# A change to a kernel

A Trainium2 kernel in raw Bass. Each change is traced through the code before it is run; then its result is given, and at the end why.

## The inputs

From the reference program:

~~~python
kernel_name = 'mk_seq_postln_d1_jaxref_r4_0bc02e'
~~~

The reference program's inputs, by name, type and shape:

~~~text
L0_attn_x: float32 [2, 2048, 256]
L0_attn_Wq: float32 [1024, 256]
L0_attn_Wk: float32 [1024, 256]
L0_attn_Wv: float32 [1024, 256]
L0_attn_Wo: float32 [256, 1024]
L0_attn_Wg: float32 [16, 256]
L0_attn_Wb: float32 [16, 256]
L0_attn_cq_w: float32 [1024, 1, 4]
L0_attn_cq_b: float32 [1024]
L0_attn_ck_w: float32 [1024, 1, 4]
L0_attn_ck_b: float32 [1024]
L0_attn_cv_w: float32 [1024, 1, 4]
L0_attn_cv_b: float32 [1024]
L0_ffn_gate_w: float32 [64, 256]
L0_ffn_gate_b: float32 [64]
L0_ffn_w1: float32 [64, 176, 256]
L0_ffn_w2: float32 [64, 256, 176]
L0_ffn_w3: float32 [64, 176, 256]
L0_ffn_ws1: float32 [352, 256]
L0_ffn_ws2: float32 [256, 352]
L0_ffn_ws3: float32 [352, 256]
~~~

## The kernel

This version passes the check below. Parts that the changes do not touch are left out, as marked.

~~~python
from contextlib import ExitStack
import concourse.bass as bass
from concourse import mybir
F32 = mybir.dt.float32
I32 = mybir.dt.int32
ALU = mybir.AluOpType
ACT = mybir.ActivationFunctionType
AX = mybir.AxisListType
NB, T, D = 2, 2048, 256
H, HD = 16, 64
NPAIR = H // 2
NTOK = NB * T
NTILE = NTOK // 128
C = 64
TAPS = 4
SPAN = 256
NSPAN = T // SPAN
NM = NSPAN * NPAIR
NG = NM // 2
SUB = 16
LANE = SUB * C + SUB
UNIT = C // SUB * LANE
REGION = 32 * UNIT
WCOLS = 2 * 3 * 128 + (TAPS + 1) * C
E, K, CAP, I = 64, 6, 128, 176
SI = 2 * I
NSLOT = E * CAP
# ... lines 28 to 35 stand in the diff
    return bass.AP(t, first * row + offset, [[row, count], *[list(d) for d in dims]])
def half(i):
    return (64 * i, 64)
class Memory:
    pass
def gates_phase(nc, a, s):
    sem = s.sem
    with ExitStack() as own:
        def sb(name, cols):
            return own.enter_context(nc.sbuf_tensor(f"gates_{name}", [128, cols], F32))
        def bank(name, banks=1):
            return own.enter_context(nc.psum_tensor(f"gates_{name}", [128, 512 * banks], F32))
        xs = sb("xs", NSPAN * 1024)
        wg = sb("wg", 64)
        z, za, ze = sb("z", 1024), sb("za", 1024), sb("ze", 1024)
        rows, erows = sb("rows", 512), sb("erows", 4 * 130)
        zero = sb("zero", (128 + NTOK) * D // 512)
        ROWS = (128 + NTOK) * D // 128
# ... lines 54 to 60 stand in the diff
        block = own.enter_context(nc.Block())
        @block.sync
        def _(sp):
            sp.dma_start(wg[:, :], a["wg"]).then_inc(w_in, 16)
            for j in range(NSPAN):
                sp.dma_start(xs[:, j * 1024:j * 1024 + 1024], a["xt"][j, :, :]).then_inc(x_in[j], 16)
# ... lines 67 to 72 stand in the diff
                             zero[:, 0:2 * REGION // 128]).then_inc(cleared, 16)
            for part in range(4):
                sp.dma_start(bass.AP(s.acc[1], part * ROWS // 4, [[ROWS, 128], [1, ROWS // 4]]),
# ... lines 76 to 85 stand in the diff
                for hf in range(2):
                    sp.dma_start(bass.AP(s.eg_rows, k * 16 * 1040 + hf * 260, [[520, 32], [65, 4], [1, 65]]),
                                 view(erows, k * 130 + hf * 65, (1, 65))).then_inc(rows_out, 16)
            sp.wait_ge(rows_out, 256)
            sp.wait_ge(cleared, 128)
        @block.tensor
        def _(pe):
            pe.wait_ge(w_in, 16)
            for j in range(NSPAN):
                pe.wait_ge(x_in[j], 16)
                for b in range(NB):
                    for c in range(4):
                        for ch in range(2):
                            for sh in range(2):
                                mm = pe.matmul(view(p_z, b * 512 + (j * 4 + c) * 16, (1, 16), parts=half(sh)),
                                               view(xs, j * 1024 + ch * 512 + b * 256 + c * C, (1, C)),
                                               view(wg, ch * 32 + (sh ^ b) * 16, (1, 16)), start=ch == 0, stop=ch == 1)
                mm.then_inc(logits, 1)
            pe.wait_ge(const_in, 32)
            pe.wait_ge(dve, 7)
            pe.matmul(p_cum[:, :], s.const[:, C_INCL:C_INCL + 128], g, start=True, stop=True).then_inc(sums, 1)
            pe.matmul(p_suf[:, :], s.const[:, C_SUF:C_SUF + 128], g, start=True, stop=True).then_inc(sums, 1)
            for b, blocks in ((0, C_SAME), (1, C_SWAP)):
                pe.matmul(view(p_end, b * 256, (4, NM), (1, 4)), s.const[:, blocks:blocks + 128],
                          view(z, b * 4, (8, NM), (1, 4)), start=True, stop=True).then_inc(sums, 1)
            pe.wait_ge(dve, 8)
            for k in range(4):
                pe.transpose(p_row[:, k * 128:k * 128 + 128], za[:, k * 128:k * 128 + 128],
                             s.const[:, C_ID:C_ID + 128]).then_inc(sums, 1)
        @block.vector
        def _(ve):
# ... lines 117 to 122 left out
            ve.tensor_scalar(za[:, :], z[:, :], -1.0, None, ALU.mult).then_inc(dve, 1)
            ve.wait_ge(dve, 5)
            ve.tensor_tensor(za[:, :], za[:, :], z[:, :], ALU.max).then_inc(dve, 1)
            ve.wait_ge(act, 2)
# ... lines 127 to 134 stand in the diff
            ve.wait_ge(sums, 8)
            ve.tensor_copy(rows[:, :], p_row[:, :]).then_inc(dve, 1)
        @block.scalar
        def _(ac):
            ac.wait_ge(dve, 6)
            ac.activation(ze[:, :], za[:, :], ACT.Exp, scale=-1.0).then_inc(act, 1)
            ac.wait_ge(act, 1)
# ... lines 142 to 154 stand in the diff
            po.memset(zero[:, :], 0.0).then_inc(pool, 1)
            po.memset(s.state[:, :], 0.0).then_inc(pool, 1)
            po.memset(s.carry[:, :], 0.0).then_inc(pool, 1)
            po.memset(s.half_power[:, :], 0.5).then_inc(pool, 1)
# ... lines 159 to 164 stand in the diff
        def sb(name, cols):
            return own.enter_context(nc.sbuf_tensor(f"delta_{name}", [128, cols], F32))
        def two(name, cols):
            return [sb(f"{name}{i}", cols) for i in range(2)]
        def bank(name, banks=1):
            return own.enter_context(nc.psum_tensor(f"delta_{name}", [128, 512 * banks], F32))
        def both(name):
# ... lines 172 to 183 stand in the diff
        xt_in, w_in, r_in, eg_in, kk_out = both("xt_in"), both("w_in"), both("r_in"), both("eg_in"), both("kk_out")
# ... lines 185 to 190 stand in the diff
            sem(f"d_{n}") for n in ("squared", "kv_out", "rt_out", "u_out", "o_done", "xit_out"))
        conv_k, conv_q, gated, masked, norms, recip = (
# ... lines 193 to 200 stand in the diff
        def ring(m):
            return m % 8 * 1024
        def is_macro(m):
            return 0 <= m < NM
        def inverse_macro(t):
            return t - 5
        def chain_step(t, part):
            group, c = (t - 7) // 2, (t - 7) % 2 * 2 + part
            return (group, c) if 0 <= group < NG else None
# ... lines 210 to 212 left out
        @block.sync
        def _(sp):
            def load_rows(m):
# ... lines 216 to 224 stand in the diff
                    sp.wait_ge(gated, m - 1)
                for h in range(2):
                    sp.dma_start(view(eg[e], 0, (260, 2), (1, 260), parts=half(h)),
                                 bass.AP(s.eg_rows, m * 1040 + h * 260,
# ... lines 229 to 239 left out
            def store_kk(m):
# ... lines 241 to 244 left out
                for sh in range(2):
                    sp.dma_start(bass.AP(s.n_scratch[group % 2], (m % 2 * 16 + sh * 8) * UNIT, [[C, C], [UNIT, 8], [1, C]]),
                                 view(kkq, ring(m), (C, 8), (1, C), parts=half(sh))).then_inc(kk_out[group % 2], 16)
            def load_blocks(group):
# ... lines 249 to 251 left out
                sp.dma_start(view(kb, 0, (SUB, SUB), (1, SUB)),
                             bass.AP(s.n_scratch[group % 2], 0, [[LANE, 128], [C, SUB], [1, SUB]])).then_inc(kb_in, 16)
# ... lines 254 to 273 left out
            def store_o(group):
                src, at = o[group % 2], first_pair(group) * 128 * NTOK + group * 2 // NPAIR * SPAN
# ... lines 276 to 278 left out
                for sh in range(2):
                    sp.dma_start(bass.AP(s.ot, at + (sh ^ 1) * 64 * NTOK + T, [[NTOK, 64], [128 * NTOK, 2], [1, SPAN]]),
                                 view(src, 512, (SPAN, 2), (1, SPAN), parts=half(sh))).then_inc(o_out[group % 2], 16)
# ... lines 282 to 285 left out
            for t in range(SLOTS):
# ... lines 287 to 302 left out
                if t % 2 == 0 and 0 <= (t - 4) // 2 < NG:
                    store_inverse((t - 4) // 2)
                    load_inverse(t - 4)
            store_o(NG - 1)
            for i in range(2):
                sp.wait_ge(o_out[i], 48 * NG // 2)
        @block.tensor
# ... lines 310 to 317 stand in the diff
                    if m >= 1:
                        pe.wait_ge(tap_q, m)
                    pe.wait_ge(w_in[e], 16 * (m // 2 + 1))
                    if m % NPAIR == 0:
                        pe.wait_ge(xt_in[m // 8 % 2], 16 * (m // 16 + 1))
                for ch in range(2):
                    mm = pe.matmul(p_j[:, :], w[e][:, (ch * 3 + n) * 128:(ch * 3 + n) * 128 + 128],
                                   xt[m // 8 % 2][:, ch * 512:ch * 512 + 512], start=ch == 0, stop=ch == 1)
                mm.then_inc(done, 1)
            def turn(m):
# ... lines 328 to 330 left out
                pe.wait_ge(conv_k, 3 * m + 3)
# ... lines 332 to 337 left out
                pe.wait_ge(carried, m + 1)
                for c in range(4):
                    for tap in range(TAPS + 1):
                        for b, h in QUADS:
                            token = view(hist[e], 518 + b * 259 + c * C + tap, (1, C), parts=half(h))
                            if tap == TAPS:
                                token = view(const, C_ONES, (1, C), parts=half(h))
                            mm = pe.matmul(view(p_xy, b * 512 + 256 + c * C, (1, C), parts=half(h ^ b)), token,
# ... lines 346 to 351 stand in the diff
                pe.wait_ge(kv_out, m + 1)
                for c in range(4):
                    for b, h in QUADS:
                        at = b * 256 + c * C
                        mm = pe.matmul(view(p_xy, b * 512 + c * 128, (1, 128), parts=half(h ^ b)),
# ... lines 357 to 384 stand in the diff
                    pe.wait_ge(s_out, n)
                if c == 0:
                    pe.wait_ge(gated, group * 2 + 2)
                for q in range(2):
                    for b, h in QUADS:
                        mm = pe.matmul(view(p_c, b * 512 + q * C, (1, C), parts=half(h ^ b)),
                                       view(kqg, ring(group * 2 + q) + b * 256 + c * C, (1, C), parts=half(h)),
                                       view(state, ((pair + q) * 2 + b) * C, (1, C), parts=half(h)), start=True, stop=True)
                mm.then_inc(ks, 1)
# ... lines 394 to 397 left out
                for q in range(2):
                    for b, h in QUADS:
                        mm = pe.matmul(view(p_d, b * 512 + q * 256 + c * C, (1, C), parts=half(h ^ b)),
                                  view(state, ((pair + q) * 2 + b) * C, (1, C), parts=half(h)),
                                  view(kqg, ring(group * 2 + q) + 512 + b * 256 + c * C, (1, C), parts=half(h)),
                                  start=c == 0 and q == 0, stop=False, skip_group_check=True)
                mm.then_inc(qs, 1)
            def chain_solve(group, c):
                n = group * 4 + c
# ... lines 407 to 412 stand in the diff
                            mm = pe.matmul(view(p_c, b * 512 + 128 + q * C, (1, C), parts=half(sh)),
                                           view(kkq, ring(group * 2 + q) + b * 256 + c * C, (1, C), parts=half(sh)),
                                           view(r, (b * 2 + q) * C, (1, C), parts=half(sh)), start=True, stop=True)
                mm.then_inc(tr, 1)
            def chain_update(group, c):
                n = group * 4 + c
                pe.wait_ge(u_out, n + 1)
                if c == 0:
                    pe.wait_ge(kp_out, group * 2 + 2)
                for q in range(2):
                    for b, h in QUADS:
                        mm = pe.matmul(view(p_c, b * 512 + 256 + q * C, (1, C), parts=half(h)),
                                       view(kpv, ring(group * 2 + q) + b * 256 + c * C, (1, C), parts=half(h ^ b)),
                                       view(u, (b * 2 + q) * C, (1, C), parts=half(h ^ b)), start=True, stop=True)
                mm.then_inc(ds, 1)
# ... lines 428 to 430 left out
                for q in range(2):
                    for b in range(NB):
                        for sh in range(2):
                            mm = pe.matmul(view(p_d, b * 512 + q * 256 + c * C, (1, C), parts=half(sh)),
# ... lines 435 to 437 left out
                mm.then_inc(pu, 1)
            for t in range(SLOTS):
                m, before, mi = t, t - 1, inverse_macro(t)
# ... lines 441 to 443 left out
                if is_macro(m):
# ... lines 445 to 447 left out
                if is_macro(mi):
                    inverse_r(mi)
                if one:
# ... lines 451 to 456 stand in the diff
                    chain_state(*two_)
                if is_macro(m):
                    project(m, 1, proj_v)
                if two_:
                    chain_solve(*two_)
                if is_macro(mi):
                    inverse_ry1(mi)
# ... lines 464 to 472 left out
        def _(ve):
            def conv(m, i, tapped, done):
                e = m % 2
                out = view(kq[e], i * 512, (256, 2), (1, 256))
                for tap in (2, 1, 0):
                    if tap == 2:
                        ve.wait_ge(tapped, m + 1)
                        ve.wait_ge(carried, m + 1)
                    else:
                        ve.wait_ge(done, 3 * m + 2 - tap)
                    column = (m % NPAIR * 2 + i) * (TAPS + 1) + tap
                    ve.scalar_tensor_tensor(out, view(hist[e], i * 2 * 518 + tap, (259, 2), (1, 256)),
                                            cw[:, column:column + 1], out, ALU.mult, ALU.add).then_inc(done, 1)
            def gate(m):
                e = m % 2
                ve.wait_ge(eg_in[e], 32 * (m // 2 + 1))
                ve.wait_ge(conv_k, 3 * m + 3)
# ... lines 490 to 492 left out
                ve.tensor_tensor(view(kqg, ring(m), (512, 2), (C, 8), (1, C)), view(kq[e], 0, (512, 2), (C, 8), (1, C)),
                                 view(eg[e], 0, (1, 2), (C + 1, 8), (1, C)), ALU.mult).then_inc(gated, 1)
            def lengths(m):
                ve.wait_ge(squared, m + 1)
                if m >= 1:
                    ve.wait_ge(small, m)
                ve.tensor_reduce(n2[:, :], view(sq, 0, (C, 8), (1, C)), AX.X, ALU.add).then_inc(norms, 1)
            def inverse_lengths(m):
                ve.wait_ge(clipped, m + 1)
                ve.reciprocal(rn[:, :], n2[:, :]).then_inc(recip, 1)
            def mask(m):
                e = m % 2
                ve.wait_ge(prods, m + 1)
                ve.wait_ge(weighted, m + 1)
                if m >= 8:
                    ve.wait_ge(pu, (m // 2 - 3) * 4)
                ve.tensor_tensor(view(kkq, ring(m), (C, 8), (512, 2), (1, C)), view(p_xy, 0, (128, 8), (C, 2), (1, C)),
                                 view(ex[e], 0, (C + 1, 8), (1, 2), (1, C)), ALU.mult).then_inc(masked, 1)
            def substitute(group, rows):
                for row in rows:
                    i, left, at = row + 1, SUB - 1 - row, group * 30 + row * 2
                    if row == 0:
                        ve.wait_ge(kb_in, 16 * (group + 1))
                        ve.wait_ge(xi_set, group + 1)
                    else:
                        ve.wait_ge(subst, at)
                    ve.tensor_tensor(view(outer, 0, (left, i), (1, left)), view(xi, row, (SUB, i), (0, left)),
                                     view(kb, row * SUB + row + 1, (0, i), (1, left)), ALU.mult).then_inc(subst, 1)
# ... lines 521 to 529 stand in the diff
                if c == 0:
                    ve.wait_ge(vp_out, group * 2 + 2)
                ve.tensor_tensor(view(r, 0, (128, 2), (C, 2), (1, C)),
                                 view(kpv, ring(group * 2) + 512 + c * C, (256, 2), (1024, 2), (1, C)),
                                 view(p_c, 0, (512, 2), (C, 2), (1, C)), ALU.subtract).then_inc(r_out, 1)
            def update(group, c):
                n = group * 4 + c
                ve.wait_ge(ds, n + 1)
                ve.wait_ge(sd_out, n + 1)
                ve.tensor_tensor(view(state, first_pair(group) * 128, (C, 2), (128, 2), (1, C)),
                                 view(sd, 0, (128, 2), (C, 2), (1, C)),
                                 view(p_c, 256, (512, 2), (C, 2), (1, C)), ALU.add).then_inc(s_out, 1)
            for t in range(SLOTS):
# ... lines 543 to 576 stand in the diff
        def _(ac):
            def history(m, n, projected, done):
                e = m % 2
                ac.wait_ge(projected, m + 1)
                if n == 0 and m >= 2:
                    ac.wait_ge(conv_k, 3 * (m - 1))
                    ac.wait_ge(saved, m - 1)
# ... lines 584 to 588 left out
                if done is not None:
                    op.then_inc(done, 1)
            def last_tap(m, i, done):
# ... lines 592 to 594 left out
                    ac.wait_ge(gated, m - 1)
                ac.activation(kq[e][:, i * 512:i * 512 + 512], p_j[:, :], ACT.Identity, bias=cw[:, column + 4:column + 5],
# ... lines 597 to 606 stand in the diff
                    ac.wait_ge(norms, m)
                ac.activation(view(sq, 0, (256, 2), (1, 256)), view(p_xy, 0, (512, 2), (1, 256)), ACT.Square).then_inc(squared, 1)
                if m >= 8:
                    ac.wait_ge(ds, (m // 2 - 3) * 4)
                ac.activation(view(kpv, ring(m), (256, 2), (512, 2), (1, 256)),
# ... lines 612 to 618 stand in the diff
            def turn_inverse(group):
                ac.wait_ge(subst, 30 * (group + 1))
                if group >= 1:
                    ac.wait_ge(x_out[(group - 1) % 2], 32 * ((group - 1) // 2 + 1))
                ac.activation(view(xit, 0, (SUB, SUB), (1, SUB)), view(xi, 0, (1, SUB), (SUB, SUB)), ACT.Copy).then_inc(xit_out, 1)
            def output(group):
# ... lines 625 to 627 left out
                ac.activation(view(o[group % 2], 0, (512, 2), (1, 512)), view(p_d, 0, (512, 2), (1, 512)), ACT.Copy,
                              scale=HD ** -0.5).then_inc(o_done, 1)
# ... lines 630 to 637 stand in the diff
                    solved(*one)
                if is_macro(m):
                    last_tap(m, 0, tap_k)
                if is_macro(mi):
# ... lines 642 to 647 stand in the diff
                    history(m, 1, proj_v, hist_v)
                if two_:
# ... lines 650 to 652 left out
                if is_macro(m):
# ... lines 654 to 656 left out
        def _(po):
            def carry_in(m):
# ... lines 659 to 662 left out
                if m >= NPAIR:
                    po.wait_ge(saved, m - NPAIR + 1)
                po.tensor_copy(view(hist[e], 0, (259, 6), (1, 3)),
                               view(carry, m % NPAIR * 18, (3, 6), (1, 3))).then_inc(carried, 1)
            def carry_out(m):
                po.wait_ge(tap_q, m + 1)
# ... lines 669 to 688 stand in the diff
            def factors(m):
                po.wait_ge(recip, m + 1)
                po.tensor_tensor(bp[:, :], s.beta[:, m * 8:m * 8 + 8], rn[:, :], ALU.mult).then_inc(clipped_bp, 1)
                po.tensor_tensor(fk[:, :], s.kd[:, m * 8:m * 8 + 8], rn[:, :], ALU.mult).then_inc(clipped_bp, 1)
            def weight(m):
                e = m % 2
                po.wait_ge(exped, m + 1)
                po.wait_ge(clipped_bp, 2 * m + 1)
                po.tensor_tensor(view(ex[e], 1, (C + 1, 8), (1, C)), view(ex[e], 1, (C + 1, 8), (1, C)),
                                 view(bp, 0, (1, 8), (0, C)), ALU.mult).then_inc(weighted, 1)
            def scale_keys(m):
                po.wait_ge(kv_out, m + 1)
                po.wait_ge(clipped_bp, 2 * m + 2)
                po.tensor_tensor(view(kpv, ring(m), (C, 8), (1, C)), view(kpv, ring(m), (C, 8), (1, C)),
                                 view(fk, 0, (1, 8), (0, C)), ALU.mult).then_inc(kp_out, 1)
            def scale_values(m):
                po.tensor_tensor(root[:, :], n2[:, :], view(s.half_power, 0, (0, 8)), ALU.pow).then_inc(small, 1)
                po.wait_ge(small, m + 1)
                po.tensor_tensor(view(kpv, ring(m) + 512, (C, 8), (1, C)), view(kpv, ring(m) + 512, (C, 8), (1, C)),
                                 view(root, 0, (1, 8), (0, C)), ALU.mult).then_inc(vp_out, 1)
            def decay_state(group, c):
# ... lines 710 to 712 left out
                po.tensor_tensor(view(sd, 0, (128, 2), (C, 2), (1, C)),
                                 view(state, first_pair(group) * 128, (C, 2), (128, 2), (1, C)),
                                 view(s.eg_end, group * 16 + c, (4, 2), (8, 2), (0, C)), ALU.mult).then_inc(sd_out, 1)
            clipped_bp = sem("d_factors")
            for t in range(SLOTS):
                m, before, mi = t, t - 1, inverse_macro(t)
# ... lines 719 to 723 left out
                if is_macro(mi):
                    off_diagonal(mi)
                if is_macro(before):
                    carry_out(before)
                if t % 2 and 0 <= (t - 3) // 2 < NG:
                    group = (t - 3) // 2
# ... lines 730 to 737 stand in the diff
                    clip(before)
                    factors(before)
                    weight(before)
                    scale_keys(before)
                    scale_values(before)
def expert_weights(sp, a, s, e):
    at = e % s.ahead
    sp.dma_start(s.w13[:, at * 704:at * 704 + 704], a["w13"][e, :, :]).then_inc(s.w13_in[at], 16)
    sp.dma_start(s.w2[0:88, at * 512:at * 512 + 512], a["w2"][e, :, :]).then_inc(s.w2_in[at], 16)
def mix_phase(nc, a, s):
    sem = s.sem
    with ExitStack() as own:
        def sb(name, cols, dt=F32):
            return own.enter_context(nc.sbuf_tensor(f"mix_{name}", [128, cols], dt))
# ... lines 752 to 759 left out
        ot, xr, y1, x1t, xz = some(2, "ot", 2048), some(2, "xr", D), some(2, "y1", D), some(2, "x1t", D), some(2, "xz", D)
# ... lines 761 to 768 left out
        wo_in, weights_in, preset = sem("m_wo_in"), sem("m_weights_in"), sem("m_preset")
# ... lines 770 to 773 left out
        y1_out, st_out, mv_out, negmax_out, rsum_out, score_out, biased_out, m8_out, m6_out, rep_out, mask_out = (
            sem(f"m_{n}") for n in ("y1_out", "st_out", "mv_out", "negmax_out", "rsum_out", "score_out", "biased_out",
                                    "m8_out", "m6_out", "rep_out", "mask_out"))
# ... lines 777 to 835 left out
        def _(pe):
            def project(i):
# ... lines 838 to 842 left out
                for p in range(NPAIR):
                    mm = pe.matmul(p_y[i % 2][:, 0:D], ot[i // 2 % 2][:, p * 256 + i % 2 * 128:p * 256 + i % 2 * 128 + 128],
                                   wo[:, p * D:p * D + D], start=p == 0, stop=p == NPAIR - 1)
                mm.then_inc(y_done, 1)
            def route(i):
# ... lines 848 to 852 left out
                for ch in range(2):
                    mm = pe.matmul(p_g[:, 0:E], x1t[i % 2][:, ch * 128:ch * 128 + 128], gw[:, ch * E:ch * E + E],
# ... lines 855 to 864 left out
            def shared_up(i):
                for wt, dst, free, done in ((ws1, p_h1, silu, up1), (ws3, p_h3, h_out, up3)):
                    if i >= 1:
                        pe.wait_ge(free, i)
                    for piece in range(3):
                        for ch in range(2):
                            mm = pe.matmul(dst[:, piece * 128:piece * 128 + 128],
# ... lines 872 to 874 left out
            def shared_down(i):
# ... lines 876 to 878 left out
                for piece in range(3):
                    mm = pe.matmul(p_z[:, 0:D], ht[:, piece * 128:piece * 128 + 128], ws2[:, piece * D:piece * D + D],
                                   start=piece == 0, stop=piece == 2)
                mm.then_inc(down, 1)
            def turn(i):
# ... lines 884 to 886 left out
                for ch in range(2):
                    mm = pe.transpose(p_t[:, ch * 128:ch * 128 + 128], x1[i % 4][:, ch * 128:ch * 128 + 128], ident)
# ... lines 889 to 1041 left out
def expert_phase(nc, a, s):
    sem = s.sem
    with ExitStack() as own:
        def sb(name, cols, dt=F32):
            return own.enter_context(nc.sbuf_tensor(f"expert_{name}", [128, cols], dt))
# ... lines 1047 to 1058 left out
        HALF = I // 2
# ... lines 1060 to 1069 left out
        def _(po):
# ... lines 1071 to 1076 left out
            def add(e):
# ... lines 1078 to 1092 left out
        def _(pe):
            def turn(e):
# ... lines 1095 to 1097 left out
                for ch in range(2):
                    mm = pe.transpose(p_x[e % 2][:, ch * 128:ch * 128 + 128], xb[e % 4][:, ch * 128:ch * 128 + 128], ident)
                mm.then_inc(turned, 1)
            def hidden(e):
                at = e % s.ahead
# ... lines 1103 to 1106 left out
                for piece in range(4):
                    for ch in range(2):
                        mm = pe.matmul(p_h[e % 2][0:HALF, piece * 128:piece * 128 + 128],
# ... lines 1110 to 1112 left out
            def output(e):
                at = e % s.ahead
# ... lines 1115 to 1118 left out
                for piece in range(2):
                    mm = pe.matmul(p_y[e % 2][:, 0:D], ht[e % 2][0:HALF, piece * 128:piece * 128 + 128],
# ... lines 1121 to 1143 left out
        def _(ac):
# ... lines 1145 to 1154 left out
            def weighted(e):
# ... lines 1156 to 1167 left out
def combine_phase(nc, a, s, out):
    sem = s.sem
    with ExitStack() as own:
        def two(name, cols):
            return [own.enter_context(nc.sbuf_tensor(f"combine_{name}{i}", [128, cols], F32)) for i in range(2)]
        first, second, total, res = two("first", 1024), two("second", 1024), two("total", 1024), two("res", 1024)
        st, mv, rstd, shift = two("st", 24), two("mv", 8), two("rstd", 4), two("shift", 4)
        loaded, stored = [sem(f"c_loaded{i}") for i in range(2)], [sem(f"c_stored{i}") for i in range(2)]
        summed, st_out, mv_out, eps, power, mean, shifted, done = (
# ... lines 1177 to 1212 left out
        def _(po):
            for g in range(GROUPS):
# ... lines 1215 to 1221 left out
                po.tensor_scalar(shift[e][:, :], view(mv[e], 0, (2, 4)), -1.0, None, ALU.mult).then_inc(mean, 1)
                po.wait_ge(power, g + 1)
                po.wait_ge(mean, g + 1)
                po.tensor_tensor(shift[e][:, :], shift[e][:, :], rstd[e][:, :], ALU.mult).then_inc(shifted, 1)
        @block.scalar
        def _(ac):
            for g in range(GROUPS):
# ... lines 1229 to 1232 left out
                for k in range(4):
                    ac.activation(res[e][:, k * D:k * D + D], total[e][:, k * D:k * D + D], ACT.Identity,
                                  bias=shift[e][:, k:k + 1], scale=rstd[e][:, k:k + 1]).then_inc(done, 1)
def program(nc, a, out):
    with ExitStack() as ctx:
        s = Memory()
        def sb(name, cols, dt=F32):
            return ctx.enter_context(nc.sbuf_tensor(name, [128, cols], dt))
        def dram(name, shape, dt=F32):
            return nc.dram_tensor(name, shape, dt, kind="Internal")
        s.sem = lambda name: nc.alloc_semaphore(name=name)
        s.const = sb("const", C_END)
        s.minus_half, s.half_power = sb("minus_half", 1), sb("half_power", 1)
        s.g_rows = dram("g_rows", [NM * 1024])
        s.eg_rows = dram("eg_rows", [NM * 1040])
# ... lines 1248 to 1250 left out
        s.x1 = dram("x1", [128 + NTOK, D + E])
        s.tok = dram("slot_tokens", [NSLOT, 1], I32)
        s.acc = [dram(f"acc{i}", [128 + NTOK, D]) for i in range(2)]
# ... lines 1254 to 1260 stand in the diff
            delta_phase(nc, a, s)
        s.ahead = 12
        s.w13, s.w2 = sb("w13", s.ahead * 704), sb("w2", s.ahead * 512)
        s.w13_in = [s.sem(f"w13_in{i}") for i in range(s.ahead)]
        s.w2_in = [s.sem(f"w2_in{i}") for i in range(s.ahead)]
# ... lines 1266 to 1268 left out
def constants():
    import numpy as np
    c = np.zeros((128, C_END), np.float32)
    i, j = np.indices((128, 128))
    same = i // C == j // C
    c[:, C_ID:C_ID + 128] = i == j
    c[:, C_INCL:C_INCL + 128] = same & (i <= j)
    c[:, C_SUF:C_SUF + 128] = same & (i > j)
# ... lines 1277 to 1288 stand in the diff
    from concourse.bass_utils import run_bass_kernel_spmd
    g = {k.removeprefix("L0_"): np.asarray(v) for k, v in inputs.items()}
    f = np.ascontiguousarray
    def in_chunks(m):
        return f(m.T.reshape(2, 128, -1).transpose(1, 0, 2).reshape(128, -1))
    def padded(m, rows):
        return np.concatenate([m, np.zeros((rows - m.shape[0], m.shape[1]), m.dtype)])
    x = g["attn_x"].reshape(NTOK, D)
    xt = x.T.reshape(2, 128, NB, NSPAN, SPAN).transpose(3, 1, 0, 2, 4).reshape(NSPAN, 128, 1024)
    wg = np.stack([np.concatenate([g["attn_Wg"][h::2], g["attn_Wb"][h::2]]) for h in range(2)])
    wg = wg.transpose(2, 0, 1).reshape(2, 128, 32).transpose(1, 0, 2).reshape(128, 64)
    wqkv = np.stack([g[f"attn_W{n}"].reshape(NPAIR, 128, 2, 128) for n in "kvq"])
    wqkv = wqkv.transpose(1, 4, 3, 0, 2).reshape(NPAIR, 128, 768)
    taps = np.concatenate([g["attn_cv_w"][:, 0, :], g["attn_cv_b"][:, None]], 1).reshape(NPAIR, 2, C, TAPS + 1)
    diag = np.zeros((NPAIR, 2, C, TAPS + 1, C), np.float32)
    diag[:, :, np.arange(C), :TAPS, np.arange(C)] = taps[:, :, :, :TAPS].transpose(2, 0, 1, 3)
# ... lines 1305 to 1312 stand in the diff
        "x": f(x),
        "wo": f(g["attn_Wo"].T.reshape(NPAIR, 128, D).transpose(1, 0, 2).reshape(128, NPAIR * D)),
        "gw": in_chunks(g["ffn_gate_w"]),
        "gb": f(g["ffn_gate_b"].reshape(1, E)),
        "ebase": f((NSLOT - np.arange(E, dtype=np.float32)).reshape(1, E)),
        "tokens": f((128 + np.arange(NTOK, dtype=np.int32)).reshape(NTILE, 128).T),
        "unused": f(np.repeat(np.arange(CAP, dtype=np.int32), E).reshape(NSLOT, 1)),
# ... lines 1320 to 1334 left out
~~~

## The check

Each version is built for the chip and then run in the instruction-level simulator with its race detector on. The run must end, and the outputs must be finite and agree with the reference within bounds. A version can fail by a data race, a semaphore race, a deadlock, NaN or inf, wrong values, a read of memory that it has not written, or a refusal by the build. The simulator fills memory that was never written with NaN and refuses most reads of bytes that still belong to an earlier tile.

## Change 1, to the kernel above

~~~diff
--- before.py
+++ after.py
@@ -28,8 +28,8 @@
 EPS = 1e-5
 NEG = -1e30
 BIG = 3e38
-C_ID, C_INCL, C_SUF, C_ONES, C_SAME, C_SWAP, C_MASK, C_OFF, C_EYE, C_STRICT, C_REST, C_END = (
-    0, 128, 256, 384, 512, 640, 768, 832, 896, 1152, 1280, 1408)
+C_ID, C_INCL, C_SUF, C_ONES, C_SAME, C_SWAP, C_OFF, C_EYE, C_STRICT, C_REST, C_END = (
+    0, 128, 256, 384, 512, 640, 768, 832, 1088, 1216, 1344)
 def view(t, offset, *dims, parts=None):
     row = t[:, :].ap[0][0]
     first, count = parts or (0, t.shape[0])
@@ -54,7 +54,7 @@
         p_z, p_cum, p_suf, p_end, p_row = bank("p_z", 2), bank("p_cum"), bank("p_suf"), bank("p_end"), bank("p_row")
         const_in, w_in = sem("g_const_in"), sem("g_w_in")
         x_in = [sem(f"g_x_in{j}") for j in range(NSPAN)]
-        rows_out, cleared = sem("g_rows_out"), sem("g_cleared")
+        rows_out, cleared, args_in = sem("g_rows_out"), sem("g_cleared"), sem("g_args_in")
         logits, sums = sem("g_logits"), sem("g_sums")
         dve, act, pool = sem("g_dve"), sem("g_act"), sem("g_pool")
         g, lb = z[:, 0:512], z[:, 512:1024]
@@ -67,6 +67,10 @@
                 if j == 1:
                     sp.dma_start(s.const[:, :], a["const"]).then_inc(const_in, 16)
                     sp.dma_start(s.cw[:, :], a["cw"]).then_inc(const_in, 16)
+            for i in range(2):
+                sp.dma_start(s.arg_l[i][:, :], a["arg_l"]).then_inc(args_in, 16)
+                sp.dma_start(s.arg_r[i][:, :], a["arg_r"]).then_inc(args_in, 16)
+            sp.wait_ge(args_in, 64)
             sp.wait_ge(pool, 1)
             for i in range(2):
                 sp.dma_start(bass.AP(s.x_scratch[i], 0, [[2 * REGION // 128, 128], [1, 2 * REGION // 128]]),
@@ -76,10 +80,10 @@
                              zero[:, 0:ROWS // 4]).then_inc(cleared, 16)
             sp.dma_start(bass.AP(s.acc[0], 0, [[D, 128], [1, D]]), zero[:, 0:D]).then_inc(cleared, 16)
             sp.dma_start(bass.AP(s.x1, 0, [[D + E, 128], [1, D + E]]), zero[:, 0:D + E]).then_inc(cleared, 16)
-            sp.wait_ge(dve, 12)
+            sp.wait_ge(dve, 11)
             for k in range(4):
                 for hf in range(2):
-                    sp.dma_start(bass.AP(s.g_rows, k * 16 * 1024 + hf * 256, [[512, 32], [64, 4], [1, 64]]),
+                    sp.dma_start(bass.AP(s.g_rows, k * 16 * 1024 + hf * 512, [[1024, 16], [64, 8], [1, 64]]),
                                  view(rows, k * 128 + hf * 64, (1, 64))).then_inc(rows_out, 16)
             sp.wait_ge(act, 7)
             for k in range(4):
@@ -127,8 +131,6 @@
             ve.scalar_tensor_tensor(z[:, :], z[:, :], 0.0, ze[:, :], ALU.min, ALU.subtract).then_inc(dve, 1)
             ve.wait_ge(sums, 1)
             ve.tensor_copy(za[:, 0:512], p_cum[:, :]).then_inc(dve, 1)
-            ve.wait_ge(dve, 8)
-            ve.tensor_scalar(s.minus_g[:, :], za[:, 0:512], -1.0, None, ALU.mult).then_inc(dve, 1)
             ve.wait_ge(sums, 2)
             ve.tensor_tensor(s.kd[:, :], lb, p_suf[:, :], ALU.add).then_inc(dve, 1)
             ve.memset(view(erows, 0, (65, 8)), 1.0).then_inc(dve, 1)
@@ -142,13 +144,13 @@
             ac.activation(ze[:, :], ze[:, :], ACT.Ln, bias=1.0).then_inc(act, 1)
             ac.wait_ge(dve, 7)
             ac.activation(s.beta[:, :], lb, ACT.Exp).then_inc(act, 1)
-            ac.wait_ge(dve, 10)
+            ac.wait_ge(dve, 9)
             ac.activation(s.kd[:, :], s.kd[:, :], ACT.Exp).then_inc(act, 1)
             ac.wait_ge(sums, 4)
             for b in range(NB):
                 ac.activation(view(s.eg_end, b * 4, (8, NM), (1, 4)), view(p_end, b * 256, (4, NM), (1, 4)),
                               ACT.Exp).then_inc(act, 1)
-            ac.wait_ge(dve, 12)
+            ac.wait_ge(dve, 11)
             ac.activation(view(erows, 1, (65, 8), (1, 64)), view(rows, 0, (64, 8), (1, 64)), ACT.Exp).then_inc(act, 1)
         @block.gpsimd
         def _(po):
@@ -159,6 +161,8 @@
             po.memset(s.minus_half[:, :], -0.5).then_inc(pool, 1)
             for ex in s.ex:
                 po.memset(view(ex, 0, (65, 8)), 0.0).then_inc(pool, 1)
+            for t in (s.noff, s.rt):
+                po.memset(t[:, :], 0.0).then_inc(pool, 1)
 def delta_phase(nc, a, s):
     sem = s.sem
     with ExitStack() as own:
@@ -172,12 +176,12 @@
             return [sem(f"d_{name}{i}") for i in range(2)]
         const, cw, carry, state = s.const, s.cw, s.carry, s.state
         xt, w, hist, kq = two("xt", 1024), two("w", WCOLS), two("hist", 6 * 259), two("kq", 1024)
-        rm, eg, ex = two("rm", 512), two("eg", 520), s.ex
+        eg, ex, arg_l, arg_r = two("eg", 520), s.ex, s.arg_l, s.arg_r
         kpv, kkq, kqg = sb("kpv", 8 * 1024), sb("kkq", 8 * 1024), sb("kqg", 8 * 1024)
         sq, n2, root, rn, bp, fk = sb("sq", 512), sb("n2", 8), sb("root", 8), sb("rn", 8), sb("bp", 8), sb("fk", 8)
         kb, xi, xit, outer = sb("kb", 256), sb("xi", 256), sb("xit", 256), sb("outer", C)
         xd = two("xd", 1024)
-        noff, rt, y1, y2 = sb("noff", 512), sb("rt", 512), sb("y1", 512), sb("y2", 512)
+        noff, rt = s.noff, s.rt
         sd, r, u = sb("sd", 256), sb("r", 256), sb("u", 256)
         o = two("o", 1024)
         p_j, p_xy, p_i, p_c, p_d = bank("p_j"), bank("p_xy", 2), bank("p_i"), bank("p_c", 2), bank("p_d", 2)
@@ -185,6 +189,7 @@
         kb_in, x_out, xd_in, o_out = sem("d_kb_in"), both("x_out"), both("xd_in"), both("o_out")
         proj_k, proj_v, proj_q = sem("d_proj_k"), sem("d_proj_v"), sem("d_proj_q")
         turned, prods, ks, qs, tr, ds, pu = (sem(f"d_{n}") for n in ("turned", "prods", "ks", "qs", "tr", "ds", "pu"))
+        arg, first_out = sem("d_arg"), sem("d_first_out")
         rt_done, rx_done, ry1_done, ry2_done = (sem(f"d_pe_{n}") for n in ("r", "rx", "ry1", "ry2"))
         tap_k, tap_q, hist_v, exped = (sem(f"d_{n}") for n in ("tap_k", "tap_q", "hist_v", "exped"))
         squared, kv_out, rt_out, u_out, o_done, xit_out = (
@@ -193,8 +198,8 @@
             sem(f"d_{n}") for n in ("conv_k", "conv_q", "gated", "masked", "norms", "recip"))
         subst, y1_out, y2_out, tt_out, r_out, s_out = (
             sem(f"d_{n}") for n in ("subst", "y1_out", "y2_out", "tt_out", "r_out", "s_out"))
-        carried, saved, arg, weighted, noff_out, kp_out, vp_out, sd_out, xi_set, clipped, small = (
-            sem(f"d_{n}") for n in ("carried", "saved", "arg", "weighted", "noff_out", "kp_out", "vp_out", "sd_out",
+        carried, saved, weighted, noff_out, kp_out, vp_out, sd_out, xi_set, clipped, small = (
+            sem(f"d_{n}") for n in ("carried", "saved", "weighted", "noff_out", "kp_out", "vp_out", "sd_out",
                                     "xi_set", "clipped", "small"))
         QUADS = [(b, h) for b in range(NB) for h in range(2)]
         SLOTS = NM + 7
@@ -216,9 +221,11 @@
                 e = m % 2
                 if m >= 2:
                     sp.wait_ge(exped, m - 1)
-                for hf in range(2):
-                    sp.dma_start(view(rm[e], 0, (256, 2), (1, 256), parts=half(hf)),
-                                 bass.AP(s.g_rows, m * 1024 + hf * 256, [[0, 64], [512, 2], [1, 256]])).then_inc(r_in[e], 16)
+                for sh in range(2):
+                    sp.dma_start(view(arg_l[e], sh * C, (1, C), parts=(64 + sh * 8, 8)),
+                                 bass.AP(s.g_rows, m * 1024 + sh * 512, [[C, 8], [1, C]])).then_inc(r_in[e], 16)
+                sp.dma_start(view(arg_r[e], 0, (1, 512), parts=(80, 2)),
+                             bass.AP(s.g_rows, m * 1024, [[512, 2], [1, 512]])).then_inc(r_in[e], 16)
             def load_decays(m):
                 e = m % 2
                 if m >= 2:
@@ -310,8 +317,10 @@
         def _(pe):
             def project(m, n, done):
                 e = m % 2
-                if n == 1:
-                    pe.wait_ge(tap_k, m + 1)
+                if n == 1 and m == 0:
+                    pe.wait_ge(tap_k, 1)
+                if n == 1 and m >= 1:
+                    pe.wait_ge(exped, m)
                 if n == 2:
                     pe.wait_ge(hist_v, m + 1)
                 if n == 0:
@@ -346,6 +355,15 @@
                                            view(w[e], 768 + tap * C, (1, C), parts=half(h)),
                                            start=tap == 0, stop=tap == TAPS)
                 mm.then_inc(turned, 1)
+            def exponents(m):
+                e = m % 2
+                pe.wait_ge(r_in[e], 48 * (m // 2 + 1))
+                if m + 1 < NM:
+                    pe.wait_ge(tap_k, m + 2)
+                else:
+                    pe.wait_ge(tap_q, NM)
+                pe.matmul(p_j[:, :], view(arg_l[e], 0, (1, 128), parts=(0, 82)), view(arg_r[e], 0, (1, 512), parts=(0, 82)),
+                          start=True, stop=True).then_inc(arg, 1)
             def products(m):
                 e = m % 2
                 pe.wait_ge(conv_q, 3 * m + 3)
@@ -357,28 +375,28 @@
                                        view(kq[e], at, (1, C), parts=half(h)),
                                        view(kq[e], at, (512, 2), (1, C), parts=half(h)), start=True, stop=True)
                 mm.then_inc(prods, 1)
-            def by_unit(lhs, l_at, rhs, r_at, done):
+            def by_unit(lhs, rhs, at, first, count, done):
                 for g in range(8):
                     for sh in range(2):
-                        mm = pe.matmul(view(p_i, g * C, (1, C), parts=half(sh)),
-                                       view(lhs, l_at + g * C, (1, C), parts=half(sh)),
-                                       view(rhs, r_at + g * C, (1, C), parts=half(sh)), start=True, stop=True)
+                        mm = pe.matmul(view(p_i, g * C + first, (1, count), parts=half(sh)),
+                                       view(lhs, g * C, (1, C), parts=half(sh)),
+                                       view(rhs, at + g * C + first, (1, count), parts=half(sh)), start=True, stop=True)
                 mm.then_inc(done, 1)
             def inverse_r(m):
                 if m >= 1:
                     pe.wait_ge(tt_out, m)
                 pe.wait_ge(noff_out, m + 1)
                 pe.wait_ge(xd_in[m % 2], 64 * (m // 2 + 1))
-                by_unit(noff, 0, xd[m % 2], 512, rt_done)
+                by_unit(noff, xd[m % 2], 512, 0, 48, rt_done)
             def inverse_rx(m):
                 pe.wait_ge(rt_out, m + 1)
-                by_unit(rt, 0, xd[m % 2], 0, rx_done)
+                by_unit(rt, xd[m % 2], 0, 16, 48, rx_done)
             def inverse_ry1(m):
                 pe.wait_ge(y1_out, m + 1)
-                by_unit(rt, 0, y1, 0, ry1_done)
+                by_unit(rt, kkq, ring(m), 32, 32, ry1_done)
             def inverse_ry2(m):
                 pe.wait_ge(y2_out, m + 1)
-                by_unit(rt, 0, y2, 0, ry2_done)
+                by_unit(rt, kkq, ring(m), 48, 16, ry2_done)
             def chain_state(group, c):
                 n, pair = group * 4 + c, first_pair(group)
                 if n >= 1:
@@ -407,6 +425,7 @@
                 pe.wait_ge(r_out, n + 1)
                 if c == 0:
                     pe.wait_ge(tt_out, group * 2 + 2)
+                    pe.wait_ge(first_out, group * 2 + 2)
                 for q in range(2):
                     for b in range(NB):
                         for sh in range(2):
@@ -451,6 +470,7 @@
                     chain_update(*one)
                 if is_macro(before):
                     turn(before)
+                    exponents(before)
                 if is_macro(mi):
                     inverse_rx(mi)
                 if two_:
@@ -521,9 +541,11 @@
                     ve.wait_ge(subst, at + 1)
                     ve.tensor_tensor(view(xi, row + 1, (SUB, i), (1, left)), view(xi, row + 1, (SUB, i), (1, left)),
                                      view(outer, 0, (left, i), (1, left)), ALU.subtract).then_inc(subst, 1)
-            def horner(m, product, out, done):
+            def horner(m, product, first, done):
+                dims = (C, 8), (1, C - first)
                 ve.wait_ge(product, m + 1)
-                ve.tensor_tensor(out, xd[m % 2][:, 0:512], p_i[:, :], ALU.subtract).then_inc(done, 1)
+                ve.tensor_tensor(view(kkq, ring(m) + first, *dims), view(xd[m % 2], first, *dims), view(p_i, first, *dims),
+                                 ALU.subtract).then_inc(done, 1)
             def residual(group, c):
                 n = group * 4 + c
                 ve.wait_ge(ks, n + 1)
@@ -543,34 +565,41 @@
                 m, before, mi = t, t - 1, inverse_macro(t)
                 one, two_ = chain_step(t, 0), chain_step(t, 1)
                 subst_group = (t - 3) // 2
+                odd, even = t % 2 == 1 and 0 <= subst_group < NG, t % 2 == 0 and 0 <= subst_group < NG
                 if is_macro(mi - 1):
-                    horner(mi - 1, ry2_done, kkq[:, ring(mi - 1):ring(mi - 1) + 512], tt_out)
+                    horner(mi - 1, ry2_done, 48, tt_out)
                 if one:
                     residual(*one)
                 if is_macro(before):
                     conv(before, 1, tap_q, conv_q)
+                if even:
+                    substitute(subst_group, range(6, 8))
                 if one:
                     update(*one)
-                if t % 2 == 0 and 0 <= subst_group < NG:
-                    substitute(subst_group, range(8, SUB - 1))
                 if is_macro(before):
                     gate(before)
+                if even:
+                    substitute(subst_group, range(8, 12))
+                if is_macro(m):
+                    conv(m, 0, tap_k, conv_k)
                 if is_macro(mi):
-                    horner(mi, rx_done, y1[:, :], y1_out)
+                    horner(mi, rx_done, 16, y1_out)
                 if two_:
                     residual(*two_)
                 if is_macro(before):
                     lengths(before)
-                if is_macro(m):
-                    conv(m, 0, tap_k, conv_k)
+                if even:
+                    substitute(subst_group, range(12, SUB - 1))
+                if odd:
+                    substitute(subst_group, range(0, 3))
                 if is_macro(before):
                     inverse_lengths(before)
-                if t % 2 and 0 <= subst_group < NG:
-                    substitute(subst_group, range(0, 8))
+                if is_macro(mi):
+                    horner(mi, ry1_done, 32, y2_out)
                 if two_:
                     update(*two_)
-                if is_macro(mi):
-                    horner(mi, ry1_done, y2[:, :], y2_out)
+                if odd:
+                    substitute(subst_group, range(3, 6))
                 if is_macro(before):
                     mask(before)
         @block.scalar
@@ -597,10 +626,10 @@
                               scale=cw[:, column + 3:column + 4]).then_inc(done, 1)
             def decay(m):
                 e = m % 2
-                ac.wait_ge(arg, 2 * m + 2)
+                ac.wait_ge(arg, m + 1)
                 if m >= 2:
                     ac.wait_ge(masked, m - 1)
-                ac.activation(view(ex[e], 1, (C + 1, 8), (1, C)), view(rm[e], 0, (C, 8), (1, C)), ACT.Exp).then_inc(exped, 1)
+                ac.activation(view(ex[e], 1, (C + 1, 8), (1, C)), view(p_j, 0, (C, 8), (1, C)), ACT.Exp).then_inc(exped, 1)
             def keys_values(m):
                 ac.wait_ge(turned, m + 1)
                 if m >= 1:
@@ -612,7 +641,9 @@
                               view(p_xy, 0, (512, 2), (256, 2), (1, 256)), ACT.Copy).then_inc(kv_out, 1)
             def turned_r(m):
                 ac.wait_ge(rt_done, m + 1)
-                ac.activation(rt[:, :], p_i[:, :], ACT.Copy).then_inc(rt_out, 1)
+                ac.activation(view(rt, 0, (C, 8), (1, 48)), view(p_i, 0, (C, 8), (1, 48)), ACT.Copy).then_inc(rt_out, 1)
+                ac.activation(view(kkq, ring(m), (C, 8), (1, SUB)), view(xd[m % 2], 0, (C, 8), (1, SUB)),
+                              ACT.Copy).then_inc(first_out, 1)
             def solved(group, c):
                 ac.wait_ge(tr, group * 4 + c + 1)
                 ac.activation(view(u, 0, (128, 2), (1, 128)), view(p_c, 128, (512, 2), (1, 128)), ACT.Copy).then_inc(u_out, 1)
@@ -630,8 +661,6 @@
             for t in range(SLOTS):
                 m, before, mi = t, t - 1, inverse_macro(t)
                 one, two_ = chain_step(t, 0), chain_step(t, 1)
-                if is_macro(before):
-                    decay(before)
                 if is_macro(m):
                     history(m, 0, proj_k, None)
                 if one:
@@ -642,6 +671,7 @@
                     turned_r(mi)
                 if is_macro(before):
                     keys_values(before)
+                    decay(before)
                 if t % 2 == 0 and 0 <= (t - 4) // 2 < NG:
                     turn_inverse((t - 4) // 2)
                 if is_macro(m):
@@ -669,20 +699,12 @@
                 po.wait_ge(hist_v, m + 1)
                 po.tensor_copy(view(carry, m % NPAIR * 18, (3, 6), (1, 3)),
                                view(hist[m % 2], 256, (259, 6), (1, 3))).then_inc(saved, 1)
-            def exponents(m):
-                e = m % 2
-                po.wait_ge(r_in[e], 32 * (m // 2 + 1))
-                po.tensor_tensor(view(rm[e], 0, (C, 8), (1, C)), view(rm[e], 0, (C, 8), (1, C)),
-                                 view(const, C_MASK, (0, 8), (1, C)), ALU.add).then_inc(arg, 1)
-                po.wait_ge(arg, 2 * m + 1)
-                po.tensor_tensor(view(rm[e], 0, (C, 8), (1, C)), view(rm[e], 0, (C, 8), (1, C)),
-                                 view(s.minus_g, m * 8, (1, 8), (0, C)), ALU.add).then_inc(arg, 1)
             def off_diagonal(m):
                 po.wait_ge(masked, m + 1)
                 if m >= 1:
                     po.wait_ge(rt_done, m)
-                po.tensor_tensor(view(noff, 0, (C, 8), (1, C)), view(kkq, ring(m), (C, 8), (1, C)),
-                                 view(const, C_OFF, (0, 8), (1, C)), ALU.mult).then_inc(noff_out, 1)
+                po.tensor_tensor(view(noff, SUB, (C, 8), (1, 48)), view(kkq, ring(m) + SUB, (C, 8), (1, 48)),
+                                 view(const, C_OFF + SUB, (0, 8), (1, 48)), ALU.mult).then_inc(noff_out, 1)
             def clip(m):
                 po.wait_ge(norms, m + 1)
                 po.tensor_scalar(n2[:, :], n2[:, :], 1e-24, None, ALU.max).then_inc(clipped, 1)
@@ -730,8 +752,6 @@
                     if group >= 1:
                         po.wait_ge(x_out[(group - 1) % 2], 32 * ((group - 1) // 2 + 1))
                     po.tensor_copy(xi[:, :], const[:, C_EYE:C_EYE + SUB * SUB]).then_inc(xi_set, 1)
-                if is_macro(m):
-                    exponents(m)
                 if two_:
                     decay_state(*two_)
                 if is_macro(before):
@@ -1254,7 +1274,8 @@
         with nc.cleanup_on_exit(), ExitStack() as attention:
             def asb(name, cols):
                 return attention.enter_context(nc.sbuf_tensor(name, [128, cols], F32))
-            s.minus_g, s.beta, s.kd, s.eg_end = (asb(n, 512) for n in ("minus_g", "beta", "kd", "eg_end"))
+            s.beta, s.kd, s.eg_end, s.noff, s.rt = (asb(n, 512) for n in ("beta", "kd", "eg_end", "noff", "rt"))
+            s.arg_l, s.arg_r = [asb(f"arg_l{i}", 128) for i in range(2)], [asb(f"arg_r{i}", 512) for i in range(2)]
             s.cw, s.state, s.carry = asb("cw", NPAIR * 2 * (TAPS + 1)), asb("state", 1024), asb("carry", NPAIR * 18)
             s.ex = [asb(f"ex{i}", 520) for i in range(2)]
             gates_phase(nc, a, s)
@@ -1277,12 +1298,23 @@
     c[:, C_ONES:C_ONES + 128] = 1
     c[:, C_SAME:C_SAME + 128] = same
     c[:, C_SWAP:C_SWAP + 128] = ~same
-    c[:, C_MASK:C_MASK + C] = np.where(i[:, :C] % C <= j[:, :C], 0, NEG)
     c[:, C_OFF:C_OFF + C] = i[:, :C] % C // SUB != j[:, :C] // SUB
     c[:, C_EYE:C_EYE + SUB * SUB] = np.eye(SUB).reshape(-1)
     c[:, C_STRICT:C_STRICT + 128] = i < j
     c[:, C_REST:C_REST + 128] = i >= j
     return c
+def exponent_operands():
+    import numpy as np
+    left, right = np.zeros((128, 128), np.float32), np.zeros((128, 512), np.float32)
+    key, query = np.indices((C, C))
+    for n in range(8):
+        right[0:C, n * C:n * C + C] = np.where(key <= query, 0, NEG)
+        for sh in range(2):
+            right[64 + sh * 8 + n, n * C:n * C + C] = -1
+    for sh in range(2):
+        left[0:C, sh * C:sh * C + C] = np.eye(C)
+        left[80 + sh, sh * C:sh * C + C] = 1
+    return left, right
 def kernel(**inputs):
     import numpy as np
     import concourse.bacc as bacc
@@ -1305,8 +1337,11 @@
     diag[:, :, 0, TAPS, :] = taps[:, :, :, TAPS]
     cw = np.stack([np.concatenate([g[f"attn_c{n}_w"][:, 0, :], g[f"attn_c{n}_b"][:, None]], 1)
                    .reshape(NPAIR, 128, TAPS + 1) for n in "kq"])
+    left, right = exponent_operands()
     arrays = {
         "const": constants(),
+        "arg_l": left,
+        "arg_r": right,
         "xt": f(xt),
         "wg": f(wg),
         "wqkv": f(np.concatenate([wqkv, diag.reshape(NPAIR, 128, 320)], 2)),
~~~

### Trace

1. The hunks, in order.
- Constants: `C_MASK` goes; the later offsets shift, `C_END` 1408 to 1344.
- Gates: new `args_in`; four loads into `s.arg_l`/`s.arg_r`; `dve` waits 12 to 11 and 10 to 9; `minus_g` op removed; `g_rows` store re-laid; `noff`, `rt` zeroed on Pool.
- Delta buffers: `rm`, `y1`, `y2` go; `noff`, `rt` persistent; `first_out` new, `arg` now counted by PE.
- `load_rows`: three DMAs, `r_in` 48 a macro.
- PE: `exponents` into `p_j`; `project(n==1)` waits `exped`; `by_unit` takes column ranges; `chain_solve` waits `first_out`.
- DVE: `horner` writes `kkq` in place; slot order and substitution ranges change.
- ACT: `decay` reads `p_j` and moves after `keys_values`; `turned_r` gains a copy.
- Pool: `exponents` removed, `off_diagonal` narrowed.
- Host: `exponent_operands`, two arrays.

2. Offsets: OFF 768+64=832, EYE 832+256=1088, STRICT 1216, REST 1344 = END. They tile.

3. `dve` counts: 7 is z, 8 the za copy, 9 kd, 10 the erows memset, 11 rows. The new waits 9 and 11 match. The removed `ve.wait_ge(dve, 8)` also ordered the read of `lb` after increment 7. Does kd now read `lb` too early? The Trainium skill's VectorE page says program order alone does not make such a read safe. DVE still waits `sums` 1, and PE raised that only after `pe.wait_ge(dve, 7)`. The order holds through PE.

4. `g_rows`: partition p of block k is macro p//8, unit g=p%8. The address is m*1024 + hf*512 + g*64 + j, with 16*8=128 rows and end at 1024 per macro. `load_rows` reads m*1024+sh*512 as [8,64] into partitions 64+8sh, columns sh*64; then two rows of 512 into partitions 80 and 81. Sides agree.

5. The matmul value at output row sh*64+key, column g*64+query: rows 0..63 give eye times mask, so 0 or -1e30. Rows 64+8sh+n give G[key] times -1, only for n=g, and the other half's rows have zero in `left`. Row 80+sh gives G[query]. The sum is G[query]-G[key]+mask, as before. K=82 from partition 0, N=512 fp32, one bank. Are all 82 rows written? Whole-tile loads precede, and `sp.wait_ge(args_in, 64)` equals 4*16. The row loads come in the delta block, after it.

6. `r_in[e]`: macro 0 gives 48, macro 2 gives 96; PE waits 48*(m//2+1). Can two loads fill one count? `load_rows(m)` waits `exped` m-1, meaning decay(m-2), which follows `arg` and the older r_in wait. That also covers the WAR on both operands.

7. `p_j`, slot t: project K; history and last_tap read it; `exponents(t-1)` waits `tap_k` t+1, last_tap(t,0). decay(t-1) reads it, raising `exped` to t; `project(t,1)` waits `exped` t. Slot 0 waits `tap_k` 1. Last trip: t=NM waits `tap_q` NM, the last reader of Q. No PE write meets an ACT read.

8. Inverse algebra. `noff` columns 0..15 are zero because rows 16 and up are masked there; the gates memset supplies that. noff.T times the second xd half is zero in columns 48..63 if that half is the block-diagonal transpose, so 48 columns suffice and `rt`'s last 16 stay at the memset zero. With M strictly block-upper, column block 0 of the result is X, block 1 is exact after one pass, block 2 after two, block 3 after three. The passes cover 16..63, 32..63, 48..63, and each `by_unit` range equals its `horner` range: (16,48), (32,32), (48,16). No unwritten PSUM column is read in the pass.

9. `kkq` in place: who still needs the old product? off_diagonal reads columns 16..63; y1 overwrites them after rx_done, rt_out, rt_done, noff_out. The ACT copy touches only 0..15. `store_kk` reads all columns by DMA; ACT writes after xd_in, which descends from substitution on `kb` loaded from that store. The wait on `kk_out` inside load_blocks is in left-out lines, but the load needs that data regardless.

10. `first_out` comes after `rt_out`, so y1 and tt_out(m) do not directly imply it. Two readers matter. chain_solve waits first_out group*2+2 explicitly. The other is the WAR on `xd[m%2]`: a reload gated on tt_out(m) might overtake the ACT copy. In slot m+5 DVE runs mask, waiting `weighted`, which follows `exped` of decay, placed after turned_r on ACT, whose queue is strict FIFO. tt_out(m) is issued in slot m+6, after that mask. In the tail, with no mask, `update(*two_)` waits ds, then u_out from solved(two_), again after turned_r. So tt_out(m) does imply the copy finished. mask(m+8) waits pu of m's group, behind chain_solve.

11. `p_i`: rx waits rt_out; ry1 waits y1_out; ry2 waits y2_out; the next r waits tt_out. Each prior read is done. The `rt` rewrite follows rt_done, itself behind tt_out.

12. Deadlock, a middle slot. PE exponents needs last_tap(t,0), which needs proj_k, solved(one) and gate(t-2): all earlier. ACT decay needs that matmul; it sits after turned_r and keys_values, fed by inverse_r and turn, both before exponents or independent of it. DVE `horner(mi, rx)` needs PE inverse_rx, after exponents, which needs nothing later from DVE. horner ry1 now precedes update(two_): ry1 follows chain_solve(two_), fed by residual(two_) above it. No cycle.

13. Substitution rows: odd 0..2, 3..5; even 6..7, 8..11, 12..14; fifteen rows in order, so 30 increments. At an even slot turn_inverse waits them all; rows 12..14 follow lengths(before), fed by keys_values, which precedes turn_inverse on ACT. At odd slots row 0 needs kb_in and xi_set. Pool sets xi before clip, so moving the rows ahead of inverse_lengths makes no loop. SP's slot order is left out; its load_rows wait on decay needs nothing from the moved rows.

14. Gate memsets of `noff` and `rt` cross the block end exactly as `state` and `ex` do. Space: +1792 columns persistent, less 64 of `const`, -3072 in delta; gates stays near 60 KB of its own. Each new DVE operand pair has one PSUM input; the Pool operands are SBUF.

15. Weighing: counts, algebra and orders all close on printed lines, apart from SP's left-out slot order and load waits. The riskiest new access is the ACT copy from `xd` to `kkq`; it is closed by `pe.wait_ge(first_out, group * 2 + 2)` and by mask's `ve.wait_ge(weighted, m + 1)` or the update chain. The forecast is a pass.

Verdict before the run: it passes the check (chance of passing: 85 in 100).

### Result

The version failed with a data race.

~~~text
RaceCondition: Single-core race (core 0)
WRITE(carry) without proper synchronization with prior op READ(carry) which is Pool instruction #14, but this WRITE is only synchronized with Pool instructions through #13.
Prior Instruction I-27888 :  PL TensorCopy out=[dt.float32@delta_hist0_set:[[1554, 128], [259, 6], [1, 3]]] in=[dt.float32@carry_set:[[144, 128], [1, 18]]]  update:S[d_carried]++1
Current Instruction I-27892 :  PL TensorCopy wait:S[d_hist_v]>=1 out=[dt.float32@carry_set:[[144, 128], [1, 18]]] in=[dt.float32@delta_hist0_set+256:[[1554, 128], [259, 6], [1, 3]]]  update:S[d_saved]++1
~~~

## Trying a fix

The prior instruction is `carry_in(0)`, Pool instruction #14, which reads `carry` and raises `d_carried`. The current one is `carry_out(0)`, which writes those bytes after `hist_v` 1; its waits reach Pool only through #13. `tap_q` and `hist_v` come from ACT and imply no completion of #14. Before the change, Pool's `exponents(m)` waited `arg` 2m+1, raised by Pool itself, likely after `carry_in(m)`, and so ordered this pair. Removing it set off the race. `carry_out(m)` needs `carried` m+1; waiting there guards the writer directly and adds no instruction. The other printed Pool reuses remain ordered: `bp` by `weighted`, `mask` and `recip`; `fk` by `small`; `root` by the next macro's `clipped` and `recip`.

~~~diff
--- before.py
+++ after.py
@@ -696,4 +696,5 @@
                                view(carry, m % NPAIR * 18, (3, 6), (1, 3))).then_inc(carried, 1)
             def carry_out(m):
+                po.wait_ge(carried, m + 1)
                 po.wait_ge(tap_q, m + 1)
                 po.wait_ge(hist_v, m + 1)
~~~

Each `carry_in(m)` raises `carried` once, so m+1 covers exactly the read that `carry_out(m)` must follow. That read is issued a slot earlier on Pool and does not depend on this write, so the wait makes no cycle. No count or space changes. The remaining risk is a second ordering that the removed `arg` waits supplied in left-out lines, or a fault later in the new inverse; the printed chains close. Chance of passing: 85 in 100.

The patched version passed the check.

The run confirms that one wait closes the race in simulation; the patched version was not run on a chip. It cures the fault at macro 0 and gives up no part of the change; later macros likely had the order already. "adds no instruction" is not shown: the message puts one of two waits on the copy, and `carry_out` gains a third. That the read is "issued a slot earlier" rests on left-out lines.

## Why change 1 failed

The deciding rule comes from the message: Pool program order alone is not counted as order; a wait or an explicit drain must show that the read has completed. At macro 0 only the deleted `po.wait_ge(arg, 2 * m + 1)` supplied that; that it stood after `carry_in(0)` on Pool rests on left-out lines. From macro 1 on, `po.wait_ge(small, m + 1)` in `scale_values` of the macro before likely follows `carry_in(m)` in the same slot and covers it.

On a chip no harm follows. Both copies start at partition 0 over 128 partitions, and the Trainium skill's GPSIMD reference says a core starts its next instruction after finishing its share, so each core reads its `carry` rows before overwriting them. Not run on a chip.

The trace in hindsight. Step 1 noted "Pool: `exponents` removed", and no later step listed the waits that went with it. Step 12 looked only for cycles and step 7 only at `p_j`. Step 15's "counts, algebra and orders all close on printed lines" assumed that removing a producer loosens nothing else on its queue.

The printed code showed it. `carry_in` and `carry_out` touch the same `m % NPAIR * 18` columns. Before the patched version, the only waits of `carry_out` were `tap_q` and `hist_v`. Following `hist_v` back at macro 0 gives `proj_v` and `tap_k` on the printed lines, with `carried` nowhere; `history` waits `conv_k` only for `m >= 2`. The call that raises `tap_q` and the first waits of `last_tap` are left out; the message shows that they did not supply the order either. Pool's remaining printed self-waits sit in calls on `before`, or, for `saved` in `carry_in`, start at `m >= NPAIR`, so none falls in slot 0. The trace's counts for `r_in` and for `dve` recount correctly.

To carry over. When a block is removed from an engine's queue, list all its waits, those on the engine's own semaphores included, and check every later access on that queue that they ordered, the first trip included, where steady-state waits may not yet exist.
